# A change to a kernel

A Trainium2 kernel in raw Bass. Each change is traced through the code before it is run; then its result is given, and at the end why.

## The inputs

The reference program's inputs, by name, type and shape:

~~~text
x: float32 [8, 256, 1024]
itok_B_0_23: int32 [8]
itok_B_6_15: int32 [8]
L0_cond_W: float32 [1024, 1024]
L0_cond_b: float32 [1024]
L0_cond_lora_As: float32 [32, 1024, 16]
L0_cond_lora_Bs: float32 [32, 16, 1024]
L1_cond_base_weight: float32 [1024, 1024]
L1_cond_base_bias: float32 [1024]
L1_cond_lora_A_w: float32 [32, 16, 1024]
L1_cond_lora_B_w: float32 [32, 1024, 16]
~~~

## The kernel

This version passes the check below.

~~~python
from contextlib import ExitStack
import concourse.bass as bass
from concourse import mybir
F32 = mybir.dt.float32
F32R = mybir.dt.float32r
I32 = mybir.dt.int32
ALU = mybir.AluOpType
P = 128
HALF = 512
STAGE_SLOTS = 3
BANKS_D = 6
FIRST_M = 3
WARM = 13
DMA = 16
A11, A21, A12, A22, S1, S2, S3, S4 = range(8)
B11, B21, B22, T1, T2, T3, T4 = range(7)
def lora_pair(nc, xT, W0, W1T, A0, B0T, A1T, B1, b0, b1, idx0, idx1, out):
    B, _, _, QW = xT.shape
    D = W0.shape[0]
    KT = D // P
    KH = KT // 2
    T = 2 * P
    NH = D // HALF
    RK = A0.shape[-1]
    SLOTS = A0.shape[0]
    BR = B * RK
    assert BR == P and NH == 2 and QW == KH * P == HALF
    STACK = 6 * RK + 2
    AUX_ST = 3
    AA_W = KT * 4 * RK + 4 * RK
    TILES = [0, 4, 1, 5, 2, 6, 3, 7]
    SEQ = {0: 0, 4: 1, 1: 2, 5: 3, 2: 4, 6: 5, "r": 6, "c": 7, 3: 8, 7: 9}
    AUX = [0, 4, 1, "st", 5, 2, 6, 3, 7]
    with ExitStack() as ctx:
        def sb(name, shape, dt):
            return ctx.enter_context(nc.sbuf_tensor(name, shape, dt))
        def sem(name):
            return ctx.enter_context(nc.semaphore(name))
        w0_hi = sb("w0_hi", [P, KT, D], F32R)
        w0_lo = sb("w0_lo", [P, KT, D], F32R)
        w1 = sb("w1", [P, 2, KT * D], F32R)
        w1_hi = w1[:, 0, :].rearrange("p (k n) -> p k n", k=KT)
        w1_lo = w1[:, 1, :].rearrange("p (k n) -> p k n", k=KT)
        xa = sb("xa", [P, 2, 4, QW], F32R)
        a1 = sb("a1", [P, KT, 2 * BR], F32R)
        b0w = sb("b0w", [P, KT, 2 * BR + 32], F32R)
        aa = sb("aa", [P, 2, AA_W], F32R)
        c_rows = sb("c_rows", [32 + B, D], F32R)
        stage = sb("stage", [P, STAGE_SLOTS, 2 * D], F32)
        rows = sb("rows", [P, 4, HALF], F32)
        xr = sb("xr", [P, 4, QW], F32)
        g_all = sb("g_all", [P, KT, BR], F32)
        a0_raw = sb("a0_raw", [P, 2, KT * RK], F32)
        scratch = sb("scratch", [P, 2 * BR + 2], F32)
        s_t = sb("s_t", [P, BR], F32)
        h_sum = sb("h_sum", [2 * RK, T], F32)
        t_cols = sb("t_cols", [2 * RK, B], F32)
        ident = sb("ident", [P, P], F32)
        same_batch = sb("same_batch", [P, B, RK], F32)
        ones_b = sb("ones_b", [P, B], F32)
        b0_raw = sb("b0_raw", [P, KT], F32)
        t_sum = sb("t_sum", [P, 1], F32)
        idx = sb("idx", [1, 2 * B], I32)
        rb_dram = nc.dram_tensor("rb_rows", (B, STACK, D), F32, kind="Internal").ap()
        t_dram = nc.dram_tensor("t_sums", (BR, 1), F32, kind="Internal").ap()
        bias_sum = rows[:, 0:2, :].rearrange("p a n -> p (a n)")
        b1_raw = rows[:, 2:4, :].rearrange("p a n -> p (a n)")
        a1_raw = g_all[:, :, :].rearrange("p k n -> p (k n)")
        b0t_raw = b1_raw
        h_tmp = scratch[0:32, 0:T]
        r_hl = a1[:, :, :].rearrange("p k n -> p (k n)").rearrange("p (s n) -> p s n", s=2)
        rb = [r_hl[0:STACK, s, :] for s in range(2)]
        b0w_flat = b0w[:, :, :].rearrange("p k n -> p (k n)")
        b1_hl = b0w_flat[:, 0:2 * D].rearrange("p (s n) -> p s n", s=2)
        h_stack = [b0w_flat[:, s * T:(s + 1) * T] for s in range(2)]
        c_hl = [c_rows[32 * part:32 * part + B, :] for part in range(2)]
        t_raw = {t: stage[:, n, :].rearrange("p (k n) -> p k n", k=KH) for n, t in enumerate((T2, T3, T4))}
        def t_op(t, part, k):
            if t in (B11, T1):
                return (w0_hi, w0_lo)[part][:, k, (t == T1) * HALF:(t == T1) * HALF + HALF]
            if t in (B21, B22):
                return (w0_hi, w0_lo)[part][:, KH + k, (t == B22) * HALF:(t == B22) * HALF + HALF]
            at = ((t - T2) * KH + k) * HALF
            return w1[:, part, at:at + HALF]
        def t_whole(t, part):
            at = (t - T2) * KH * HALF
            return w1[:, part, at:at + KH * HALF]
        def x_op(j, part):
            if j <= A22:
                return xa[:, part, j, :]
            at = (3 * KH + j - S1) * HALF
            return w1[:, part, at:at + HALF]
        s_raw = {S1: rows[:, 0, :], S2: rows[:, 1, :], S3: xr[:, A21, :], S4: xr[:, A12, :]}
        def raw(j):
            return xr[:, j, :] if j <= A22 else s_raw[j]
        stage_q = stage[:, :, :].rearrange("p s (k n) -> p (s k) n", n=HALF)
        p1_c = [rows[:, 2, :], stage_q[:, 4, :]]
        c11 = [rows[:, 3, :], stage_q[:, 5, :]]
        u2 = [stage_q[:, 0, :], stage_q[:, 6, :]]
        u3 = [stage_q[:, 1, :], stage_q[:, 7, :]]
        u4 = [stage_q[:, 2, :], stage_q[:, 8, :]]
        c21, c22, c12 = u2, u3, u4
        banks = [ctx.enter_context(nc.psum_tensor(f"bank{i}", [P, HALF], F32)) for i in range(8)]
        X, Z, Y, V, W = (banks[i] for i in (2, 3, 4, 5, 0))
        w0_landed = [sem(f"w0_landed{s}") for s in range(STAGE_SLOTS)]
        warm_set = sem("warm_set")
        w1_landed = [sem(f"w1_landed{s}") for s in range(STAGE_SLOTS)]
        lora_landed = sem("lora_landed")
        b1_landed = sem("b1_landed")
        idx_landed = sem("idx_landed")
        b0_landed = sem("b0_landed")
        bias1_landed = sem("bias1_landed")
        x_landed = [sem(f"x_landed{j}") for j in range(4)]
        a0_landed = [sem(f"a0_landed{s}") for s in range(2)]
        bounced = sem("bounced")
        rb_landed = [sem(f"rb_landed{s}") for s in range(2)]
        stored = {q: sem(f"stored_{q}") for q in ("c11", "c12", "c21", "c22")}
        ident_made = sem("ident_made")
        masks_made = sem("masks_made")
        bias_zeroed = sem("bias_zeroed")
        diag_added = sem("diag_added")
        hi_made = sem("hi_made")
        lo_made = sem("lo_made")
        lora_hi = sem("lora_hi")
        lora_lo = sem("lora_lo")
        d_summed = sem("d_summed")
        top_copied = sem("top_copied")
        top_t1 = sem("top_t1")
        top_t1_hi = sem("top_t1_hi")
        bottom_hi = sem("bottom_hi")
        t2_made = sem("t2_made")
        t4_made = sem("t4_made")
        d_lo = {t: sem(f"d_lo_{t}") for t in (B11, T1, B21, B22)}
        t_hi = sem("t_hi")
        t_lo = sem("t_lo")
        aux_summed = sem("aux_summed")
        aux_copied = sem("aux_copied")
        aux_done = sem("aux_done")
        t_zeroed = sem("t_zeroed")
        t_bounced = sem("t_bounced")
        t_landed = sem("t_landed")
        bias_step = sem("bias_step")
        st_step = sem("st_step")
        r_summed = sem("r_summed")
        c_summed = sem("c_summed")
        rc_hi = sem("rc_hi")
        b1_hi_made = sem("b1_hi_made")
        c_hi_made = sem("c_hi_made")
        rc_lo = sem("rc_lo")
        ones_set = sem("ones_set")
        pad_set = sem("pad_set")
        aa_hi = sem("aa_hi")
        aa_ready = sem("aa_ready")
        op_hi = [sem(f"op_hi{j}") for j in range(8)]
        op_lo = [sem(f"op_lo{j}") for j in range(8)]
        s_made = {j: sem(f"s_made{j}") for j in (S1, S2, S3, S4)}
        h_summed = sem("h_summed")
        h_moved = sem("h_moved")
        h_added = sem("h_added")
        h_hi = sem("h_hi")
        h_ready = sem("h_ready")
        p_done = [sem(f"p_done{n}") for n in range(8)]
        z_full = sem("z_full")
        kept = {u: sem(f"kept_{u}") for u in ("p1", "u2", "u3", "u4")}
        made = {q: sem(f"made_{q}") for q in ("c11", "c12", "c21", "c22")}
        block = ctx.enter_context(nc.Block())
        LAST_USE = {A11: 1, A12: 2, S4: 3, A22: 4, S1: 5, S2: 6, S3: 7}
        def slot_uses(k):
            return k // STAGE_SLOTS + 1
        def splits(k):
            return 2 * k + 3
        def stage_w(k, which):
            return stage[:, k % STAGE_SLOTS, which * D:(which + 1) * D]
        def words(v):
            return v.bitcast(F32)
        def d_bank(what, h):
            return banks[(NH * SEQ[what] + h) % BANKS_D]
        @block.sync
        def _(sp):
            def load_x(b):
                for j in (A11, A21, A12, A22):
                    if b >= 1:
                        sp.wait_ge(op_lo[j], b)
                        for s in {A11: (S2, S3), A21: (S1, S3), A12: (S4,), A22: (S1,)}[j]:
                            sp.wait_ge(s_made[s], b)
                        if j in (A21, A12):
                            sp.wait_ge(op_lo[S3 if j == A21 else S4], b)
                    sp.dma_start(xr[:, j, :], xT[b, :, j, :]).then_inc(x_landed[j], DMA)
            def load_rb(b):
                if b >= 2:
                    sp.wait_ge(p_done[3], b - 1)
                    sp.wait_ge(p_done[4], b - 1)
                    sp.wait_ge(p_done[2], b - 1)
                    sp.wait_ge(z_full, b - 1)
                sp.dma_start(words(rb[b % 2]), rb_dram[b, :, :]).then_inc(rb_landed[b % 2], DMA)
            def store(b, q, h, name, tile):
                sp.wait_ge(made[name], b + 1)
                sp.dma_start(out[b * T + q * P:b * T + (q + 1) * P, h * HALF:(h + 1) * HALF], tile[b % 2]
                             ).then_inc(stored[name], DMA)
            for k in range(KT):
                s = k % STAGE_SLOTS
                if k >= STAGE_SLOTS:
                    sp.wait_ge(lo_made, splits(k - STAGE_SLOTS))
                sp.dma_start(stage_w(k, 0), W0[k * P:(k + 1) * P, :]).then_inc(w0_landed[s], DMA)
                sp.dma_start(stage_w(k, 1), W1T[k * P:(k + 1) * P, :]).then_inc(w1_landed[s], DMA)
                if k == 0:
                    sp.dma_start(idx[0:1, 0:B], idx0).then_inc(idx_landed, DMA)
                    sp.dma_start(idx[0:1, B:2 * B], idx1).then_inc(idx_landed, DMA)
                    sp.dma_start(b0_raw[:, :], b0).then_inc(b0_landed, DMA)
            sp.wait_ge(bias_zeroed, 1)
            sp.dma_start(bias_sum[0:1, :], b1).then_inc(bias1_landed, DMA)
            sp.wait_ge(lora_lo, 3)
            load_x(0)
            sp.wait_ge(aux_done, AUX_ST + 1)
            sp.dma_start(t_dram, t_sum[:, :]).then_inc(t_bounced, DMA)
            sp.wait_ge(t_zeroed, 1)
            sp.wait_ge(t_bounced, DMA)
            sp.dma_start(t_cols[RK:2 * RK, :], t_dram.rearrange("(b r) o -> r (b o)", r=RK),
                         allow_slow_non_contiguous=True).then_inc(t_landed, DMA)
            for n, (src, done) in enumerate(((r_hl, NH), (b1_hl, 2 * NH))):
                sp.wait_ge(rc_lo, done)
                for g, part in enumerate((0, 1, 0)):
                    at = (2 * g + n) * RK
                    sp.dma_start(rb_dram[:, at:at + RK, :], words(src[:, part, :])).then_inc(bounced, DMA)
            sp.wait_ge(rc_lo, 3 * NH)
            for part in range(2):
                sp.dma_start(rb_dram[:, 6 * RK + part, :], words(c_hl[part])).then_inc(bounced, DMA)
            sp.wait_ge(bounced, 8 * DMA)
            for b in range(2):
                load_rb(b)
            for b in range(B):
                if b + 1 < B:
                    load_x(b + 1)
                if 2 <= b + 1 < B:
                    load_rb(b + 1)
                store(b, 0, 0, "c11", c11)
                store(b, 1, 0, "c21", c21)
                store(b, 1, 1, "c22", c22)
                store(b, 0, 1, "c12", c12)
            for q in ("c11", "c12", "c21", "c22"):
                sp.wait_ge(stored[q], B * DMA)
        @block.gpsimd
        def _(pool):
            nc.gpsimd.memset(ident[:, :], 0.0).then_inc(ident_made, 1)
            pool.wait_ge(ident_made, 1)
            nc.gpsimd.affine_select(out=ident[:, :], in_=ident[:, :], compare_op=ALU.not_equal, fill=1.0, base=0,
                                    pattern=[[-1, P]], channel_multiplier=1).then_inc(ident_made, 1)
            nc.gpsimd.memset(ones_b[:, :], 1.0)
            nc.gpsimd.memset(same_batch[:, :, :], 1.0).then_inc(masks_made, 1)
            pool.wait_ge(masks_made, 1)
            nc.gpsimd.affine_select(out=same_batch[:, :, :], in_=same_batch[:, :, :], compare_op=ALU.is_ge, fill=0.0,
                                    base=0, pattern=[[-RK, B], [0, RK]], channel_multiplier=1).then_inc(masks_made, 1)
            pool.wait_ge(masks_made, 2)
            nc.gpsimd.affine_select(out=same_batch[:, :, :], in_=same_batch[:, :, :], compare_op=ALU.is_ge, fill=0.0,
                                    base=RK - 1, pattern=[[RK, B], [0, RK]], channel_multiplier=-1
                                    ).then_inc(masks_made, 1)
            def adapter(b):
                return pool.value_load(idx[0:1, bass.ds(b, 1)], min_val=0, max_val=SLOTS - 1)
            pool.wait_ge(idx_landed, 2 * DMA)
            with pool.Fori(0, B) as b:
                i0, i1 = adapter(b), adapter(b + B)
                pool.dma_start(a1_raw[:, bass.ds(b * BR, BR)],
                               A1T[bass.ds(i1, 1), :, :, :].rearrange("s p k r -> p (s k r)")).then_inc(lora_landed, DMA)
                pool.dma_start(b0t_raw[:, bass.ds(b * BR, BR)],
                               B0T[bass.ds(i0, 1), :, :, :].rearrange("s p k r -> p (s k r)")).then_inc(lora_landed, DMA)
            def load_a0(b):
                i0 = adapter(b)
                if b >= 2:
                    pool.wait_ge(aa_ready, b - 1)
                pool.dma_start(a0_raw[:, b % 2, :], A0[bass.ds(i0, 1), :, :, :].rearrange("s p k r -> p (s k r)")
                               ).then_inc(a0_landed[b % 2], DMA)
            load_a0(0)
            load_a0(1)
            pool.wait_ge(lora_lo, 3)
            for b in range(B):
                i1 = adapter(B + b)
                pool.dma_start(b1_raw[b * RK:(b + 1) * RK, :],
                               B1[bass.ds(i1, 1), :, :].rearrange("s r n -> (s r) n")).then_inc(b1_landed, DMA)
            for b in range(2, B):
                load_a0(b)
        @block.scalar
        def _(act):
            def high_w(k):
                act.wait_ge(diag_added, 2 * k + 1)
                nc.scalar.copy(w0_hi[:, :, k * P:(k + 1) * P],
                               stage_w(k, 0).rearrange("p (m c) -> p m c", m=KT)).then_inc(hi_made, 1)
                if k == 0:
                    act.wait_ge(w1_landed[0], DMA)
                    nc.scalar.copy(w1_hi[:, 0, HALF:D], stage_w(0, 1)[:, HALF:D]).then_inc(hi_made, 1)
                    act.wait_ge(diag_added, 2)
                    nc.scalar.copy(w1_hi[:, 0, 0:HALF], stage_w(0, 1)[:, 0:HALF]).then_inc(hi_made, 1)
                    return
                act.wait_ge(diag_added, 2 * k + 2)
                nc.scalar.copy(w1_hi[:, k, :], stage_w(k, 1)).then_inc(hi_made, 1)
            def high_lora():
                act.wait_ge(lora_landed, 2 * B * DMA)
                for src, to in ((a1_raw, a1), (b0t_raw, b0w)):
                    nc.scalar.copy(to[:, :, 0:BR].rearrange("p k (b r) -> p b k r", b=B),
                                   src.rearrange("p (b k r) -> p b k r", b=B, k=KT)).then_inc(lora_hi, 1)
                act.wait_ge(b0_landed, DMA)
                nc.scalar.copy(b0w[:, :, 2 * BR], b0_raw[:, :]).then_inc(lora_hi, 1)
            def aux_copy(j):
                act.wait_ge(aux_summed, j + 1)
                if j >= 1:
                    act.wait_ge(aux_done, j)
                n = 2 * BR + 2 if j == AUX_ST else BR
                nc.scalar.copy(scratch[:, 0:n], banks[6 + j % 2][:, 0:n]).then_inc(aux_copied, 1)
            def wait_summed(m):
                if TILES.index(m) >= FIRST_M:
                    act.wait_ge(d_summed, TILES.index(m) - FIRST_M + 1)
            def high_top(m):
                wait_summed(m)
                if m == 0:
                    act.wait_ge(lo_made, splits(KT - 1))
                a, b = d_bank(m, 0), d_bank(m, 1)
                nc.scalar.copy(t_raw[T4][:, m, :], a[:, :])
                nc.scalar.copy(w0_hi[:, m, 0:HALF], a[:, :]).then_inc(top_copied, 1)
                nc.scalar.copy(t_raw[T3][:, m, :], b[:, :]).then_inc(top_copied, 1)
                act.wait_ge(top_t1, m + 1)
                nc.scalar.copy(w0_hi[:, m, HALF:D], t_raw[T2][:, m, :]).then_inc(top_t1_hi, 1)
            def high_bottom(m):
                wait_summed(m)
                for h in range(NH):
                    nc.scalar.copy(w0_hi[:, m, h * HALF:(h + 1) * HALF], d_bank(m, h)[:, :]).then_inc(bottom_hi, 1)
            def high_x(j, b):
                if j <= A22:
                    act.wait_ge(x_landed[j], (b + 1) * DMA)
                else:
                    act.wait_ge(s_made[j], b + 1)
                if b >= 1:
                    if j == A21:
                        act.wait_ge(h_summed, b)
                    else:
                        act.wait_ge(p_done[LAST_USE[j]], b)
                    if j <= A22:
                        act.wait_ge(h_summed, b)
                nc.scalar.copy(x_op(j, 0), raw(j)).then_inc(op_hi[j], 1)
            def high_t(t):
                nc.scalar.copy(t_whole(t, 0), t_raw[t][:, :, :].rearrange("p k n -> p (k n)")).then_inc(t_hi, 1)
            def keep_p1(b):
                act.wait_ge(p_done[1], b + 1)
                if b == 1:
                    act.wait_ge(t_lo, 3)
                if b >= 2:
                    act.wait_ge(kept["u2"], b - 1)
                    act.wait_ge(kept["u3"], b - 1)
                nc.scalar.copy(p1_c[b % 2], X[:, :]).then_inc(kept["p1"], 1)
            def put_c11(b):
                act.wait_ge(p_done[2], b + 1)
                if b >= 2:
                    act.wait_ge(stored["c11"], (b - 1) * DMA)
                nc.scalar.copy(c11[b % 2], X[:, :]).then_inc(made["c11"], 1)
            for k in range(KT):
                high_w(k)
            high_lora()
            aux_copy(0)
            high_top(0)
            aux_copy(1)
            aux_copy(2)
            aux_copy(AUX_ST)
            aux_copy(4)
            high_bottom(4)
            high_top(1)
            high_bottom(5)
            aux_copy(5)
            high_top(2)
            aux_copy(6)
            high_bottom(6)
            aux_copy(7)
            aux_copy(8)
            for j in (A11, A21, A12, A22):
                high_x(j, 0)
            for h in range(NH):
                act.wait_ge(r_summed, h + 1)
                nc.scalar.mul(r_hl[:, 0, h * HALF:(h + 1) * HALF], d_bank("r", h)[:, :], 2.0).then_inc(rc_hi, 1)
            act.wait_ge(b1_landed, B * DMA)
            for h in range(NH):
                nc.scalar.copy(b1_hl[:, 0, h * HALF:(h + 1) * HALF], b1_raw[:, h * HALF:(h + 1) * HALF]
                               ).then_inc(b1_hi_made, 1)
            for h in range(NH):
                act.wait_ge(c_summed, h + 1)
                nc.scalar.copy(c_hl[0][:, h * HALF:(h + 1) * HALF], d_bank("c", h)[0:B, :]).then_inc(c_hi_made, 1)
            high_top(3)
            act.wait_ge(d_summed, KT - FIRST_M)
            for j in (S1, S4, S2):
                high_x(j, 0)
            high_bottom(7)
            act.wait_ge(t2_made, KH)
            high_t(T2)
            keep_p1(0)
            high_x(S3, 0)
            act.wait_ge(t4_made, KH)
            high_t(T4)
            high_t(T3)
            put_c11(0)
            for j in (A11, A21, A12, A22, S2, S1):
                high_x(j, 1)
            for b in range(1, B):
                if b == 1:
                    for j in (S4, S3):
                        high_x(j, 1)
                else:
                    high_x(S4, b)
                keep_p1(b)
                if b + 1 < B:
                    high_x(A11, b + 1)
                    high_x(A21, b + 1)
                    high_x(S2, b + 1)
                put_c11(b)
                if b + 1 < B:
                    high_x(A12, b + 1)
                    high_x(S1, b + 1)
                    high_x(S3, b + 1)
                    high_x(A22, b + 1)
        @block.vector
        def _(dve):
            def low_w(k):
                for which, landed in ((0, w0_landed), (1, w1_landed)):
                    dve.wait_ge(landed[k % STAGE_SLOTS], slot_uses(k) * DMA)
                    if k == 0 and which == 0:
                        dve.wait_ge(ident_made, 2)
                    block_k = stage_w(k, which)[:, k * P:(k + 1) * P]
                    nc.vector.tensor_tensor(block_k, block_k, ident[:, :], ALU.add).then_inc(diag_added, 1)
                dve.wait_ge(hi_made, splits(k - 1) + 1 if k else 1)
                nc.vector.tensor_tensor(w0_lo[:, :, k * P:(k + 1) * P],
                                        stage_w(k, 0).rearrange("p (m c) -> p m c", m=KT),
                                        w0_hi[:, :, k * P:(k + 1) * P], ALU.subtract).then_inc(lo_made, 1)
                if k == 0:
                    for n, h in enumerate((1, 0)):
                        cols = slice(h * HALF, (h + 1) * HALF)
                        dve.wait_ge(hi_made, n + 2)
                        nc.vector.tensor_tensor(w1_lo[:, 0, cols], stage_w(0, 1)[:, cols], w1_hi[:, 0, cols], ALU.subtract
                                                ).then_inc(lo_made, 1)
                    return
                dve.wait_ge(hi_made, splits(k))
                nc.vector.tensor_tensor(w1_lo[:, k, :], stage_w(k, 1), w1_hi[:, k, :], ALU.subtract
                                        ).then_inc(lo_made, 1)
            def low_lora():
                for n, (src, to) in enumerate(((a1_raw, a1), (b0t_raw, b0w))):
                    dve.wait_ge(lora_hi, n + 1)
                    nc.vector.tensor_tensor(to[:, :, BR:2 * BR].rearrange("p k (b r) -> p b k r", b=B),
                                            src.rearrange("p (b k r) -> p b k r", b=B, k=KT),
                                            to[:, :, 0:BR].rearrange("p k (b r) -> p b k r", b=B),
                                            ALU.subtract).then_inc(lora_lo, 1)
                dve.wait_ge(lora_hi, 3)
                nc.vector.tensor_tensor(b0w[:, :, 2 * BR + 1], b0_raw[:, :], b0w[:, :, 2 * BR],
                                        ALU.subtract).then_inc(lora_lo, 1)
            def g_add(j):
                dve.wait_ge(aux_copied, j + 1)
                nc.vector.tensor_tensor(g_all[:, AUX[j], :], banks[6 + j % 2][:, BR:2 * BR], scratch[:, 0:BR],
                                        ALU.add).then_inc(aux_done, 1)
            def low_top(m):
                a, b = d_bank(m, 0), d_bank(m, 1)
                dve.wait_ge(top_copied, 2 * m + 1)
                nc.vector.tensor_tensor(w0_lo[:, m, 0:HALF], a[:, :], w0_hi[:, m, 0:HALF], ALU.subtract
                                        ).then_inc(d_lo[B11], 1)
                dve.wait_ge(top_copied, 2 * m + 2)
                nc.vector.tensor_tensor(t_raw[T2][:, m, :], b[:, :], t_raw[T4][:, m, :], ALU.subtract
                                        ).then_inc(top_t1, 1)
                dve.wait_ge(top_t1_hi, m + 1)
                nc.vector.tensor_tensor(w0_lo[:, m, HALF:D], t_raw[T2][:, m, :], w0_hi[:, m, HALF:D], ALU.subtract
                                        ).then_inc(d_lo[T1], 1)
            def low_bottom(m):
                t = m - KH
                c, d = d_bank(m, 0), d_bank(m, 1)
                dve.wait_ge(bottom_hi, 2 * t + 2)
                dve.wait_ge(d_lo[T1], t + 1)
                nc.vector.tensor_tensor(t_raw[T2][:, t, :], d[:, :], t_raw[T2][:, t, :], ALU.subtract
                                        ).then_inc(t2_made, 1)
                nc.vector.tensor_tensor(t_raw[T3][:, t, :], d[:, :], t_raw[T3][:, t, :], ALU.subtract)
                nc.vector.tensor_tensor(w0_lo[:, m, HALF:D], d[:, :], w0_hi[:, m, HALF:D], ALU.subtract
                                        ).then_inc(d_lo[B22], 1)
                nc.vector.tensor_tensor(w0_lo[:, m, 0:HALF], c[:, :], w0_hi[:, m, 0:HALF], ALU.subtract
                                        ).then_inc(d_lo[B21], 1)
                dve.wait_ge(t2_made, t + 1)
                nc.vector.tensor_tensor(t_raw[T4][:, t, :], c[:, :], t_raw[T2][:, t, :], ALU.subtract
                                        ).then_inc(t4_made, 1)
            def bias_add(k):
                for n, part in enumerate((w1_hi, w1_lo)):
                    if 2 * k + n == 0:
                        dve.wait_ge(bias1_landed, DMA)
                    else:
                        dve.wait_ge(bias_step, 2 * k + n)
                    nc.vector.scalar_tensor_tensor(out=bias_sum, in0=part[:, k, :], scalar=b0_raw[:, k:k + 1],
                                                   in1=bias_sum, op0=ALU.mult, op1=ALU.add).then_inc(bias_step, 1)
            def low_x(j, b):
                dve.wait_ge(op_hi[j], b + 1)
                nc.vector.tensor_tensor(x_op(j, 1), raw(j), x_op(j, 0), ALU.subtract).then_inc(op_lo[j], 1)
            def sum_s1(b):
                dve.wait_ge(x_landed[A21], (b + 1) * DMA)
                dve.wait_ge(x_landed[A22], (b + 1) * DMA)
                if b >= 1:
                    dve.wait_ge(op_lo[S1], b)
                nc.vector.tensor_tensor(s_raw[S1], xr[:, A21, :], xr[:, A22, :], ALU.add).then_inc(s_made[S1], 1)
            def sum_s2(b):
                dve.wait_ge(x_landed[A11], (b + 1) * DMA)
                if b >= 1:
                    dve.wait_ge(op_lo[S2], b)
                dve.wait_ge(s_made[S1], b + 1)
                nc.vector.tensor_tensor(s_raw[S2], s_raw[S1], xr[:, A11, :], ALU.subtract).then_inc(s_made[S2], 1)
            def sum_s3(b):
                dve.wait_ge(op_lo[A21], b + 1)
                nc.vector.tensor_tensor(s_raw[S3], xr[:, A11, :], xr[:, A21, :], ALU.subtract).then_inc(s_made[S3], 1)
            def sum_s4(b):
                dve.wait_ge(op_lo[A12], b + 1)
                dve.wait_ge(s_made[S2], b + 1)
                nc.vector.tensor_tensor(s_raw[S4], xr[:, A12, :], s_raw[S2], ALU.subtract).then_inc(s_made[S4], 1)
            def low_t(n, t):
                dve.wait_ge(t_hi, n + 1)
                nc.vector.tensor_tensor(t_whole(t, 1), t_raw[t][:, :, :].rearrange("p k n -> p (k n)"), t_whole(t, 0),
                                        ALU.subtract).then_inc(t_lo, 1)
            def factors(b):
                s = b % 2
                to = aa[:, s, 0:KT * 4 * RK].rearrange("p (k c) -> p k c", k=KT)
                g = g_all[:, :, b * RK:(b + 1) * RK]
                a0 = a0_raw[:, s, :].rearrange("p (k r) -> p k r", k=KT)
                dve.wait_ge(a0_landed[s], (b // 2 + 1) * DMA)
                if b >= 2:
                    dve.wait_ge(h_summed, b - 1)
                nc.vector.tensor_copy(to[:, :, 0:RK], a0).then_inc(aa_hi, 1)
                nc.vector.tensor_copy(to[:, :, RK:2 * RK], g).then_inc(aa_hi, 1)
                dve.wait_ge(aa_hi, b * 2 + 2)
                nc.vector.tensor_tensor(to[:, :, 3 * RK:4 * RK], g, to[:, :, RK:2 * RK], ALU.subtract)
                nc.vector.tensor_tensor(to[:, :, 2 * RK:3 * RK], a0, to[:, :, 0:RK], ALU.subtract).then_inc(aa_ready, 1)
            def stack_h(b):
                s = b % 2
                bank = banks[6 + s]
                dve.wait_ge(h_summed, b + 1)
                nc.vector.tensor_copy(h_tmp, bank[2 * RK:4 * RK, 0:T]).then_inc(h_moved, 1)
                dve.wait_ge(h_moved, b + 1)
                if b == 0:
                    dve.wait_ge(t_landed, DMA)
                nc.vector.scalar_tensor_tensor(out=h_sum[:, :], in0=bank[0:2 * RK, 0:T], scalar=t_cols[:, b:b + 1],
                                               in1=h_tmp, op0=ALU.add, op1=ALU.add).then_inc(h_added, 1)
                dve.wait_ge(h_added, b + 1)
                if b >= 2:
                    dve.wait_ge(p_done[2], b - 1)
                    dve.wait_ge(p_done[3], b - 1)
                    dve.wait_ge(p_done[4], b - 1)
                    dve.wait_ge(z_full, b - 1)
                nc.vector.tensor_copy(h_stack[s][0:2 * RK, :], h_sum[:, :]).then_inc(h_hi, 1)
                nc.vector.tensor_copy(h_stack[s][2 * RK:4 * RK, :], h_sum[:, :]).then_inc(h_hi, 1)
                dve.wait_ge(h_hi, b * 2 + 2)
                nc.vector.tensor_tensor(h_stack[s][4 * RK:6 * RK, :], h_sum[:, :], h_stack[s][0:2 * RK, :],
                                        ALU.subtract).then_inc(h_ready, 1)
            def make_u2(b):
                dve.wait_ge(p_done[6], b + 1)
                dve.wait_ge(kept["p1"], b + 1)
                if b == 0:
                    dve.wait_ge(t_lo, 1)
                if b >= 2:
                    dve.wait_ge(stored["c21"], (b - 1) * DMA)
                nc.vector.tensor_tensor(u2[b % 2], Y[:, :], p1_c[b % 2], ALU.add).then_inc(kept["u2"], 1)
            def make_u4(b):
                dve.wait_ge(p_done[5], b + 1)
                if b >= 2:
                    dve.wait_ge(stored["c12"], (b - 1) * DMA)
                dve.wait_ge(kept["u2"], b + 1)
                nc.vector.tensor_tensor(u4[b % 2], Z[:, :], u2[b % 2], ALU.add).then_inc(kept["u4"], 1)
            def make_u3(b):
                dve.wait_ge(p_done[7], b + 1)
                if b >= 2:
                    dve.wait_ge(stored["c22"], (b - 1) * DMA)
                nc.vector.tensor_tensor(u3[b % 2], Y[:, :], p1_c[b % 2], ALU.add).then_inc(kept["u3"], 1)
            def put_c21(b):
                dve.wait_ge(p_done[4], b + 1)
                dve.wait_ge(kept["u3"], b + 1)
                dve.wait_ge(kept["u4"], b + 1)
                nc.vector.tensor_tensor(c21[b % 2], V[:, :], u3[b % 2], ALU.add).then_inc(made["c21"], 1)
            def put_c22(b):
                dve.wait_ge(z_full, b + 1)
                dve.wait_ge(made["c21"], b + 1)
                nc.vector.tensor_tensor(c22[b % 2], Z[:, :], u3[b % 2], ALU.add).then_inc(made["c22"], 1)
            def put_c12(b):
                dve.wait_ge(p_done[3], b + 1)
                dve.wait_ge(kept["u4"], b + 1)
                nc.vector.tensor_tensor(c12[b % 2], W[:, :], u4[b % 2], ALU.add).then_inc(made["c12"], 1)
            nc.vector.memset(xa[:, 0, 0, :].bitcast(F32), 0.0).then_inc(warm_set, 1)
            nc.vector.memset(bias_sum, 0.0).then_inc(bias_zeroed, 1)
            nc.vector.memset(t_cols[:, :], 0.0).then_inc(t_zeroed, 1)
            for s in range(2):
                nc.vector.memset(aa[:, s, KT * 4 * RK:AA_W].bitcast(F32), 0.0).then_inc(pad_set, 1)
            for k in range(KT):
                low_w(k)
            low_lora()
            g_add(0)
            low_top(0)
            g_add(1)
            g_add(2)
            dve.wait_ge(aux_copied, AUX_ST + 1)
            dve.wait_ge(masks_made, 3)
            nc.vector.tensor_tensor(s_t[:, :], scratch[:, 0:BR], scratch[:, BR:2 * BR], ALU.add).then_inc(st_step, 1)
            nc.vector.tensor_tensor(t_sum[:, :], scratch[:, 2 * BR:2 * BR + 1], scratch[:, 2 * BR + 1:2 * BR + 2],
                                    ALU.add).then_inc(aux_done, 1)
            dve.wait_ge(st_step, 1)
            nc.vector.tensor_tensor(s_t[:, :], s_t[:, :], same_batch[:, :, :].rearrange("p b r -> p (b r)"),
                                    ALU.mult).then_inc(st_step, 1)
            g_add(4)
            low_bottom(4)
            low_top(1)
            bias_add(0)
            bias_add(1)
            low_bottom(5)
            g_add(5)
            bias_add(2)
            bias_add(3)
            low_top(2)
            g_add(6)
            bias_add(4)
            bias_add(5)
            low_bottom(6)
            g_add(7)
            g_add(8)
            bias_add(6)
            bias_add(7)
            for j in (A11, A21, A12, A22):
                low_x(j, 0)
            for h in range(NH):
                cols = slice(h * HALF, (h + 1) * HALF)
                dve.wait_ge(rc_hi, h + 1)
                nc.vector.scalar_tensor_tensor(out=r_hl[:, 1, cols], in0=d_bank("r", h)[:, :], scalar=2.0,
                                               in1=r_hl[:, 0, cols], op0=ALU.mult, op1=ALU.subtract
                                               ).then_inc(rc_lo, 1)
            for h in range(NH):
                cols = slice(h * HALF, (h + 1) * HALF)
                dve.wait_ge(b1_hi_made, h + 1)
                nc.vector.tensor_tensor(b1_hl[:, 1, cols], b1_raw[:, cols], b1_hl[:, 0, cols], ALU.subtract
                                        ).then_inc(rc_lo, 1)
            for h in range(NH):
                cols = slice(h * HALF, (h + 1) * HALF)
                dve.wait_ge(c_hi_made, h + 1)
                nc.vector.tensor_tensor(c_hl[1][:, cols], d_bank("c", h)[0:B, :], c_hl[0][:, cols], ALU.subtract
                                        ).then_inc(rc_lo, 1)
            factors(0)
            factors(1)
            sum_s1(0)
            sum_s2(0)
            sum_s3(0)
            sum_s4(0)
            dve.wait_ge(bounced, 8 * DMA)
            for s in range(2):
                nc.vector.memset(h_stack[s][6 * RK:6 * RK + 2, :].bitcast(F32), 1.0).then_inc(ones_set, 1)
            low_top(3)
            low_x(S1, 0)
            low_x(S4, 0)
            low_bottom(7)
            stack_h(0)
            low_x(S2, 0)
            low_t(0, T2)
            low_x(S3, 0)
            low_t(1, T4)
            low_t(2, T3)
            make_u2(0)
            make_u4(0)
            for j in (A11, A21, A12, A22):
                low_x(j, 1)
            sum_s1(1)
            sum_s2(1)
            make_u3(0)
            low_x(S2, 1)
            put_c21(0)
            put_c22(0)
            put_c12(0)
            sum_s3(1)
            sum_s4(1)
            low_x(S1, 1)
            low_x(S4, 1)
            low_x(S3, 1)
            for b in range(1, B):
                if b >= 2:
                    low_x(S4, b)
                stack_h(b)
                if b + 1 < B:
                    factors(b + 1)
                    low_x(A11, b + 1)
                    low_x(A21, b + 1)
                make_u2(b)
                if b + 1 < B:
                    sum_s1(b + 1)
                    sum_s2(b + 1)
                    low_x(S2, b + 1)
                    sum_s3(b + 1)
                    low_x(A12, b + 1)
                    sum_s4(b + 1)
                make_u4(b)
                if b + 1 < B:
                    low_x(S1, b + 1)
                make_u3(b)
                if b + 1 < B:
                    low_x(S3, b + 1)
                put_c21(b)
                put_c22(b)
                if b + 1 < B:
                    low_x(A22, b + 1)
                put_c12(b)
        @block.tensor
        def _(pe):
            mm = nc.tensor.matmul
            def d_pass(m, h, k, left, right, start, stop):
                return mm(d_bank(m, h)[:, :], left[:, m, k * P:(k + 1) * P],
                          right[:, k, h * HALF:(h + 1) * HALF], start=start, stop=stop)
            def aux(j):
                m = AUX[j]
                if j >= 2:
                    pe.wait_ge(aux_done, j - 1)
                bank = banks[6 + j % 2]
                for k in range(KT):
                    cols = slice(k * P, (k + 1) * P)
                    if k == KT - 1:
                        mm(bank[:, 0:BR], w0_lo[:, m, cols], a1[:, k, 0:BR], start=False, stop=False)
                    last = mm(bank[:, 0:2 * BR], w0_hi[:, m, cols], a1[:, k, :], start=(k == 0), stop=(k == KT - 1))
                    if k < KT - 1:
                        mm(bank[:, 0:BR], w0_lo[:, m, cols], a1[:, k, 0:BR], start=False, stop=False)
                last.then_inc(aux_summed, 1)
            def d_tile(m):
                for h in range(NH):
                    for k in range(KT):
                        d_pass(m, h, k, w0_hi, w1_hi, k == 0, False)
                        d_pass(m, h, k, w0_hi, w1_lo, False, False)
                        last = d_pass(m, h, k, w0_lo, w1_hi, False, k == KT - 1)
                last.then_inc(d_summed, 1)
            pe.wait_ge(warm_set, 1)
            for _ in range(WARM):
                mm(banks[7][:, :], xa[:, 0, 0, 0:P], xa[:, 0, 0, :], start=True, stop=True)
            for n, h in enumerate((1, 0)):
                pe.wait_ge(hi_made, n + 2)
                for m in TILES[:FIRST_M]:
                    d_pass(m, h, 0, w0_hi, w1_hi, True, False)
            pe.wait_ge(lo_made, 1)
            for h in (1, 0):
                for m in TILES[:FIRST_M]:
                    d_pass(m, h, 0, w0_lo, w1_hi, False, False)
            for n, h in enumerate((1, 0)):
                pe.wait_ge(lo_made, n + 2)
                for m in TILES[:FIRST_M]:
                    d_pass(m, h, 0, w0_hi, w1_lo, False, False)
            for k in range(1, KT):
                pe.wait_ge(hi_made, splits(k))
                for m in TILES[:FIRST_M]:
                    for h in range(NH):
                        d_pass(m, h, k, w0_hi, w1_hi, False, False)
                pe.wait_ge(lo_made, splits(k))
                for m in TILES[:FIRST_M]:
                    for h in range(NH):
                        d_pass(m, h, k, w0_hi, w1_lo, False, False)
                        d_pass(m, h, k, w0_lo, w1_hi, False, k == KT - 1)
            pe.wait_ge(lora_lo, 3)
            for j in range(FIRST_M):
                aux(j)
            pe.wait_ge(aux_done, AUX_ST - 1)
            for k in range(KT):
                for n in range(2):
                    last = mm(banks[6 + AUX_ST % 2][:, 0:2 * BR + 2], a1[:, k, n * BR:(n + 1) * BR], b0w[:, k, 0:2 * BR + 2],
                              start=(k == 0 and n == 0), stop=(k == KT - 1 and n == 1))
            last.then_inc(aux_summed, 1)
            aux(4)
            pe.wait_ge(d_lo[B11], 1)
            pe.wait_ge(top_t1, 1)
            d_tile(5)
            aux(5)
            pe.wait_ge(t4_made, 1)
            d_tile(2)
            aux(6)
            pe.wait_ge(d_lo[B11], 2)
            pe.wait_ge(top_t1, 2)
            d_tile(6)
            aux(7)
            aux(8)
            pe.wait_ge(t4_made, 2)
            pe.wait_ge(st_step, 2)
            pe.wait_ge(b1_landed, B * DMA)
            for h in range(NH):
                cols = slice(h * HALF, (h + 1) * HALF)
                bank = d_bank("r", h)
                mm(bank[:, :], s_t[:, :], b1_raw[:, cols], start=True, stop=False)
                for k in range(KT):
                    hi, lo = b0w[:, k, 0:BR], b0w[:, k, BR:2 * BR]
                    mm(bank[:, :], hi, w1_hi[:, k, cols], start=False, stop=False)
                    mm(bank[:, :], hi, w1_lo[:, k, cols], start=False, stop=False)
                    last = mm(bank[:, :], lo, w1_hi[:, k, cols], start=False, stop=(k == KT - 1))
                last.then_inc(r_summed, 1)
            pe.wait_ge(d_lo[B11], 3)
            pe.wait_ge(top_t1, 3)
            pe.wait_ge(bias_step, 2 * KT)
            for h in range(NH):
                cols = slice(h * HALF, (h + 1) * HALF)
                bank = d_bank("c", h)
                mm(bank[0:B, :], ones_b[:, :], bias_sum[:, cols], start=True, stop=True).then_inc(c_summed, 1)
            pe.wait_ge(t4_made, 3)
            d_tile(3)
            pe.wait_ge(rc_lo, NH)
            d_tile(7)
            def product(b, x, t, bank, start):
                pe.wait_ge(op_lo[x], b + 1)
                for k in range(KH):
                    tok = slice(k * P, (k + 1) * P)
                    hi, lo = x_op(x, 0)[:, tok], x_op(x, 1)[:, tok]
                    mm(bank[:, :], hi, t_op(t, 0, k), start=(start and k == 0), stop=False, skip_group_check=not start)
                    mm(bank[:, :], hi, t_op(t, 1, k), start=False, stop=False, skip_group_check=not start)
                    last = mm(bank[:, :], lo, t_op(t, 0, k), start=False, stop=(k == KH - 1),
                              skip_group_check=not start)
                return last
            def ranks(b, q, h, bank):
                return mm(bank[:, :], h_stack[b % 2][0:STACK, q * P:(q + 1) * P], rb[b % 2][:, h * HALF:(h + 1) * HALF],
                          start=False, stop=True, skip_group_check=True)
            def h_product(b):
                s = b % 2
                pe.wait_ge(aa_ready, b + 1)
                for j in (A11, A21, A12, A22):
                    pe.wait_ge(op_lo[j], b + 1)
                if b >= 2:
                    pe.wait_ge(h_added, b - 1)
                for k in range(KT):
                    kh, tok = k // KH, slice(k % KH * P, (k % KH + 1) * P)
                    for part in range(2):
                        last = mm(banks[6 + s][:, 0:T], aa[:, s, k * 4 * RK:k * 4 * RK + P],
                                  xa[:, part, 2 * kh:2 * kh + 2, tok],
                                  start=(k == 0 and part == 0), stop=(k == KT - 1 and part == 1))
                last.then_inc(h_summed, 1)
            def p1(b):
                if b == 0:
                    pe.wait_ge(d_lo[B11], KH)
                    pe.wait_ge(rc_lo, 3 * NH)
                else:
                    pe.wait_ge(made["c11"], b)
                product(b, A11, B11, X, True).then_inc(p_done[1], 1)
            def p2(b):
                if b == 0:
                    pe.wait_ge(d_lo[B21], KH)
                pe.wait_ge(kept["p1"], b + 1)
                product(b, A12, B21, X, False)
                pe.wait_ge(h_ready, b + 1)
                pe.wait_ge(rb_landed[b % 2], (b // 2 + 1) * DMA)
                if b == 0:
                    pe.wait_ge(ones_set, 2)
                ranks(b, 0, 0, X).then_inc(p_done[2], 1)
            def p3(b):
                if b == 0:
                    pe.wait_ge(d_lo[B22], KH)
                    pe.wait_ge(t4_made, KH)
                else:
                    pe.wait_ge(made["c12"], b)
                product(b, S4, B22, W, True)
                ranks(b, 0, 1, W).then_inc(p_done[3], 1)
            def p4(b):
                if b == 0:
                    pe.wait_ge(t_lo, 2)
                else:
                    pe.wait_ge(made["c21"], b)
                product(b, A22, T4, V, True)
                ranks(b, 1, 0, V).then_inc(p_done[4], 1)
            def p5(b):
                if b == 0:
                    pe.wait_ge(d_lo[T1], KH)
                else:
                    pe.wait_ge(made["c22"], b)
                product(b, S1, T1, Z, True).then_inc(p_done[5], 1)
            def fill_z(b):
                pe.wait_ge(kept["u4"], b + 1)
                ranks(b, 1, 1, Z).then_inc(z_full, 1)
            def p6(b):
                if b == 0:
                    pe.wait_ge(t_lo, 1)
                else:
                    pe.wait_ge(kept["u3"], b)
                product(b, S2, T2, Y, True).then_inc(p_done[6], 1)
            def p7(b):
                if b == 0:
                    pe.wait_ge(t_lo, 3)
                pe.wait_ge(kept["u2"], b + 1)
                product(b, S3, T3, Y, False).then_inc(p_done[7], 1)
            pe.wait_ge(pad_set, 2)
            p1(0)
            h_product(0)
            p5(0)
            p2(0)
            p3(0)
            p6(0)
            p4(0)
            fill_z(0)
            p7(0)
            for b in range(1, B):
                p1(b)
                h_product(b)
                p6(b)
                p2(b)
                p5(b)
                p7(b)
                p4(b)
                fill_z(b)
                p3(b)
def kernel(x, itok_B_0_23, itok_B_6_15, L0_cond_W, L0_cond_b, L0_cond_lora_As, L0_cond_lora_Bs,
           L1_cond_base_weight, L1_cond_base_bias, L1_cond_lora_A_w, L1_cond_lora_B_w):
    import numpy as np
    import concourse.bacc as bacc
    from concourse.bass_utils import run_bass_kernel_spmd
    x = np.asarray(x)
    B, T, D = x.shape
    kt = D // P
    def by_partition(a, axis):
        a = np.asarray(a)
        a = np.moveaxis(a, axis, 1)
        a = a.reshape(a.shape[0], kt, P, *a.shape[2:])
        return np.moveaxis(a, 2, 1)
    xq = x.reshape(B, 2, P, 2, kt // 2, P).transpose(0, 5, 3, 1, 4, 2).reshape(B, P, 4, kt // 2 * P)
    ins = {
        "xT": xq,
        "W0": np.asarray(L0_cond_W),
        "W1T": np.asarray(L1_cond_base_weight).T,
        "A0": by_partition(L0_cond_lora_As, 1),
        "B0T": by_partition(L0_cond_lora_Bs, 2),
        "A1T": by_partition(L1_cond_lora_A_w, 2),
        "B1": np.asarray(L1_cond_lora_B_w).transpose(0, 2, 1),
        "b0": np.asarray(L0_cond_b).reshape(kt, P).T,
        "b1": np.asarray(L1_cond_base_bias).reshape(1, D),
        "idx0": np.asarray(itok_B_0_23).reshape(1, B),
        "idx1": np.asarray(itok_B_6_15).reshape(1, B),
    }
    nc = bacc.Bacc("TRN2", target_bir_lowering=False, num_devices=1, dynamic_dma_scratch_size=4096)
    arrays, args = {}, []
    for name, a in ins.items():
        a = np.ascontiguousarray(a)
        arrays[name] = a
        args.append(nc.dram_tensor(name, a.shape, mybir.dt.from_np(a.dtype), kind="ExternalInput").ap())
    out = nc.dram_tensor("out", (B * T, D), F32, kind="ExternalOutput").ap()
    lora_pair(nc, *args, out)
    r = run_bass_kernel_spmd(nc, [arrays], core_ids=[0])
    return r.results[0]["out"].reshape(B, T, D)
~~~

## The check

Each version is built for the chip and then run in the instruction-level simulator with its race detector on. The run must end, and the outputs must be finite and agree with the reference within bounds. A version can fail by a data race, a semaphore race, a deadlock, NaN or inf, wrong values, a read of memory that it has not written, or a refusal by the build. The simulator fills memory that was never written with NaN and refuses most reads of bytes that still belong to an earlier tile.

## Change 1, to the kernel above

~~~diff
--- before.py
+++ after.py
@@ -36,6 +36,9 @@
             return ctx.enter_context(nc.sbuf_tensor(name, shape, dt))
         def sem(name):
             return ctx.enter_context(nc.semaphore(name))
+        idx = sb("idx", [1, 2 * B], I32)
+        ones_b = sb("ones_b", [P, B], F32)
+        b0_raw = sb("b0_raw", [P, KT], F32)
         w0_hi = sb("w0_hi", [P, KT, D], F32R)
         w0_lo = sb("w0_lo", [P, KT, D], F32R)
         w1 = sb("w1", [P, 2, KT * D], F32R)
@@ -44,6 +47,8 @@
         xa = sb("xa", [P, 2, 4, QW], F32R)
         a1 = sb("a1", [P, KT, 2 * BR], F32R)
         b0w = sb("b0w", [P, KT, 2 * BR + 32], F32R)
+        t_cols = sb("t_cols", [2 * RK, B], F32)
+        t_sum = sb("t_sum", [P, 1], F32)
         aa = sb("aa", [P, 2, AA_W], F32R)
         c_rows = sb("c_rows", [32 + B, D], F32R)
         stage = sb("stage", [P, STAGE_SLOTS, 2 * D], F32)
@@ -54,13 +59,8 @@
         scratch = sb("scratch", [P, 2 * BR + 2], F32)
         s_t = sb("s_t", [P, BR], F32)
         h_sum = sb("h_sum", [2 * RK, T], F32)
-        t_cols = sb("t_cols", [2 * RK, B], F32)
         ident = sb("ident", [P, P], F32)
         same_batch = sb("same_batch", [P, B, RK], F32)
-        ones_b = sb("ones_b", [P, B], F32)
-        b0_raw = sb("b0_raw", [P, KT], F32)
-        t_sum = sb("t_sum", [P, 1], F32)
-        idx = sb("idx", [1, 2 * B], I32)
         rb_dram = nc.dram_tensor("rb_rows", (B, STACK, D), F32, kind="Internal").ap()
         t_dram = nc.dram_tensor("t_sums", (BR, 1), F32, kind="Internal").ap()
         bias_sum = rows[:, 0:2, :].rearrange("p a n -> p (a n)")
@@ -74,6 +74,7 @@
         b1_hl = b0w_flat[:, 0:2 * D].rearrange("p (s n) -> p s n", s=2)
         h_stack = [b0w_flat[:, s * T:(s + 1) * T] for s in range(2)]
         c_hl = [c_rows[32 * part:32 * part + B, :] for part in range(2)]
+        bias_part = [stage[:, n, 3 * HALF:4 * HALF] for n in range(3)]
         t_raw = {t: stage[:, n, :].rearrange("p (k n) -> p k n", k=KH) for n, t in enumerate((T2, T3, T4))}
         def t_op(t, part, k):
             if t in (B11, T1):
@@ -139,6 +140,7 @@
         t_zeroed = sem("t_zeroed")
         t_bounced = sem("t_bounced")
         t_landed = sem("t_landed")
+        bias_scaled = sem("bias_scaled")
         bias_step = sem("bias_step")
         st_step = sem("st_step")
         r_summed = sem("r_summed")
@@ -276,6 +278,14 @@
                 i1 = adapter(B + b)
                 pool.dma_start(b1_raw[b * RK:(b + 1) * RK, :],
                                B1[bass.ds(i1, 1), :, :].rearrange("s r n -> (s r) n")).then_inc(b1_landed, DMA)
+            pool.wait_ge(bias1_landed, DMA)
+            for n in range(4 * KT):
+                cols = slice(n % 2 * HALF, (n % 2 + 1) * HALF)
+                pool.wait_ge(bias_scaled, n + 1)
+                if n >= 2:
+                    pool.wait_ge(bias_step, n - 1)
+                nc.gpsimd.tensor_tensor(bias_sum[:, cols], bias_sum[:, cols], bias_part[n % 3], ALU.add
+                                        ).then_inc(bias_step, 1)
             for b in range(2, B):
                 load_a0(b)
         @block.scalar
@@ -318,6 +328,12 @@
                 nc.scalar.copy(t_raw[T3][:, m, :], b[:, :]).then_inc(top_copied, 1)
                 act.wait_ge(top_t1, m + 1)
                 nc.scalar.copy(w0_hi[:, m, HALF:D], t_raw[T2][:, m, :]).then_inc(top_t1_hi, 1)
+            def bias_scale(k):
+                for n in range(4):
+                    part, cols = (w1_hi, w1_lo)[n // 2], slice(n % 2 * HALF, (n % 2 + 1) * HALF)
+                    if 4 * k + n >= 3:
+                        act.wait_ge(bias_step, 4 * k + n - 2)
+                    nc.scalar.mul(bias_part[(4 * k + n) % 3], part[:, k, cols], b0_raw[:, k:k + 1]).then_inc(bias_scaled, 1)
             def high_bottom(m):
                 wait_summed(m)
                 for h in range(NH):
@@ -361,15 +377,23 @@
             aux_copy(4)
             high_bottom(4)
             high_top(1)
+            bias_scale(0)
+            bias_scale(1)
             high_bottom(5)
             aux_copy(5)
+            bias_scale(2)
+            bias_scale(3)
             high_top(2)
             aux_copy(6)
+            bias_scale(4)
+            bias_scale(5)
             high_bottom(6)
             aux_copy(7)
             aux_copy(8)
             for j in (A11, A21, A12, A22):
                 high_x(j, 0)
+            bias_scale(6)
+            bias_scale(7)
             for h in range(NH):
                 act.wait_ge(r_summed, h + 1)
                 nc.scalar.mul(r_hl[:, 0, h * HALF:(h + 1) * HALF], d_bank("r", h)[:, :], 2.0).then_inc(rc_hi, 1)
@@ -475,14 +499,6 @@
                 dve.wait_ge(t2_made, t + 1)
                 nc.vector.tensor_tensor(t_raw[T4][:, t, :], c[:, :], t_raw[T2][:, t, :], ALU.subtract
                                         ).then_inc(t4_made, 1)
-            def bias_add(k):
-                for n, part in enumerate((w1_hi, w1_lo)):
-                    if 2 * k + n == 0:
-                        dve.wait_ge(bias1_landed, DMA)
-                    else:
-                        dve.wait_ge(bias_step, 2 * k + n)
-                    nc.vector.scalar_tensor_tensor(out=bias_sum, in0=part[:, k, :], scalar=b0_raw[:, k:k + 1],
-                                                   in1=bias_sum, op0=ALU.mult, op1=ALU.add).then_inc(bias_step, 1)
             def low_x(j, b):
                 dve.wait_ge(op_hi[j], b + 1)
                 nc.vector.tensor_tensor(x_op(j, 1), raw(j), x_op(j, 0), ALU.subtract).then_inc(op_lo[j], 1)
@@ -598,21 +614,13 @@
             g_add(4)
             low_bottom(4)
             low_top(1)
-            bias_add(0)
-            bias_add(1)
             low_bottom(5)
             g_add(5)
-            bias_add(2)
-            bias_add(3)
             low_top(2)
             g_add(6)
-            bias_add(4)
-            bias_add(5)
             low_bottom(6)
             g_add(7)
             g_add(8)
-            bias_add(6)
-            bias_add(7)
             for j in (A11, A21, A12, A22):
                 low_x(j, 0)
             for h in range(NH):
@@ -781,7 +789,7 @@
                 last.then_inc(r_summed, 1)
             pe.wait_ge(d_lo[B11], 3)
             pe.wait_ge(top_t1, 3)
-            pe.wait_ge(bias_step, 2 * KT)
+            pe.wait_ge(bias_step, 4 * KT)
             for h in range(NH):
                 cols = slice(h * HALF, (h + 1) * HALF)
                 bank = d_bank("c", h)
~~~

### Trace

1. The diff, hunk by hunk. Constants: `QW == KH * P == HALF` gives KH = 4, KT = 8, D = 1024. The host's `A1T` copy of BR words per batch gives KT·RK = 128, so RK = 16 and B = 8.
- Hunks 1–3: `idx`, `ones_b`, `b0_raw`, `t_cols` and `t_sum` are allocated earlier, with the same shapes.
- Hunk 4: new views `bias_part[n] = stage[:, n, 1536:2048]`, n = 0..2.
- Hunk 5: new semaphore `bias_scaled`.
- Hunk 6: GpSimd waits for `bias1_landed`, then makes 32 adds into halves of `bias_sum`, waiting on `bias_scaled` and `bias_step` and incrementing `bias_step`.
- Hunk 7: `bias_scale(k)` on ScalarE reads `w1_hi`, `w1_lo` and `b0_raw`, and writes `bias_part`.
- Hunk 8: eight `bias_scale` calls in the ScalarE stream.
- Hunks 9–10: `bias_add` and its eight calls leave VectorE.
- Hunk 11: TensorE waits for `bias_step` 32 instead of 16.

2. Space. Bytes per partition: 32768·2 + 65536 + 16384 + 8192 + 9216 + 4608 + 4096 + 24576 + 8192·2 + 4096 + 1024 + 1032 + 512 + 1024 + 512 + 512 + 32·3 + 4 + 64 = 223404. The limit is about 220 KiB (229376 − 4096). The set of tensors is unchanged and about 1.7 KiB is left for padding. Every size is a multiple of 4, so element alignment holds. The semaphores go from 106 to 107.

3. Legality. The GpSimd add has three fp32 SBUF operands of [128, 512] and no PSUM operand. The ScalarE multiply takes a [128,1] pointer, which the Trainium skill ("ScalarE: Activation LUTs") allows as a scale. Whether ScalarE may read a float32r input the Trainium skill does not say; the verdict does not rest on it.

4. Does `bias_part` clash with other users of `stage`? It is `t_raw[T2/T3/T4][:, 3, :]`. The last weight reads of `stage` end with `lo_made` 17, and `high_top(0)` holds `act.wait_ge(lo_made, splits(KT - 1))` ahead of `bias_scale(0)`. Column block 3 is next written in `high_top(3)`, which follows `act.wait_ge(c_summed, h + 1)`. That matmul follows `pe.wait_ge(bias_step, 4 * KT)`. `low_top(3)` waits for `top_copied` 7 and 8. Both sides of the borrowing are fenced.

5. The rotation, with i = 4k + n.
- i = 0: ScalarE writes part 0 with no wait. GpSimd waits `bias_scaled` ≥ 1 and adds to half 0.
- i = 2: part 2, half 0. GpSimd waits `bias_step` ≥ 1, the add of i = 0, the previous writer of that half.
- i = 3: part 0 again. ScalarE waits `bias_step` ≥ 1, the reader of part 0.
- i = 17: part 2. ScalarE waits ≥ 15 (add 14 read part 2); GpSimd waits ≥ 16 (add 15 wrote half 1).
- i = 31: part 1. ScalarE waits ≥ 29, GpSimd waits ≥ 30, and the count ends at 32.
Since 4k is even, `n % 2` names the same half on both engines. Each half receives the hi and lo product for each k, the same sum as before.

6. First reads. `bias_sum` is zeroed by VectorE, `sp.wait_ge(bias_zeroed, 1)` precedes the DMA of `b1`, and GpSimd waits for `bias1_landed`. `b0_raw` is covered by `act.wait_ge(b0_landed, DMA)` in `high_lora`, and `w1_lo` by `lo_made` 17. Later overwrites: `high_x(S1, 0)` writes `w1` after the `c_summed` wait, the VectorE writes of `w1` follow `op_hi` or `t_hi`, and `sum_s1(0)` writes `rows[:, 0, :]` after `c_hi_made`. Each has a line behind it.

7. Can a cycle form? GpSimd reaches its loop after `lora_lo` 3 and the `B1` DMAs. `bias_scale(7)` stands behind `high_bottom(6)`, `aux_copy(8)` and `high_x(j, 0)`, which need `d_tile(6)`, `aux(8)` and `load_x(0)`. All of these precede TensorE's wait for 32 or do not depend on it. `load_a0(2)` is needed only by `factors(2)`. The streams run through.

8. Waits removed with `bias_add`. One is `bias1_landed`, moved to GpSimd. The others are VectorE's waits on its own `bias_step`, the last ones (13 to 15 counted after `g_add(8)` was issued, from `bias_add(6)` on) falling between `g_add(8)` and `factors(0)`. TensorE's wait for 16 was also a wait on VectorE work issued after `g_add(8)`; it now names only GpSimd.

9. What leaned on those waits in the middle of the stream? `low_bottom(5)` and `low_bottom(6)` keep `d_lo[T1]` and `t2_made`. `low_top(2)` keeps `top_copied` and `top_t1_hi`. `g_add` keeps `aux_copied`. The "c" banks 2 and 3, last read by `low_top(2)`, keep `d_lo[B11]` 3 and `top_t1` 3. Nothing is lost there.

10. Is `g_add(8)` still ordered before `factors(0)`? It writes `g_all[:, 7, :]` and raises `aux_done` to 9. `factors(0)` runs `tensor_copy(to[:, :, RK:2 * RK], g)` with `g = g_all[:, :, 0:16]`, row 7 included. The waits on `aux_done` reach 8 on ScalarE (`aux_copy(8)`), 7 on TensorE and 4 on the sync queue; none reaches 9. VectorE's waits between the write and the read are:
- `op_hi[j]`: ScalarE has seen `aux_done` 8 and `x_landed`.
- `rc_hi`: through `r_summed`, TensorE has seen `t4_made` 2 and `aux_done` 7; through `bias_step`, GpSimd has seen `lora_lo` 3 and `bias_zeroed`.
- `b1_hi_made`: adds only `b1_landed`.
- `c_hi_made`: through `c_summed`, `d_lo[B11]` 3 and `top_t1` 3, both from `low_top(2)`, earlier than `g_add(8)`.
- `a0_landed[0]`: a DMA issued before GpSimd's `lora_lo` wait.
No chain passes through `g_add(8)` or a later VectorE instruction. The first self-wait, `aa_hi` 2, comes after the read.

11. Does program order close it? The Trainium skill ("VectorE: DVE Perf Modes") warns that the drain between Vector instructions is no visibility fence for a read after a write on the same engine, and that the vendor's compiler puts a semaphore there. It also reports that one intervening instruction hid the stale read in a measurement, and eleven stand between the two here. That is spacing, not an ordering edge, so the values may come out right while the pair remains unordered. Rows 0–6 of `g_all` are covered by `aux_done` 8 through `op_hi`; row 7 is exposed.

12. Remaining readers near `g_add(8)`. `h_product(0)` rewrites bank 6 after `aa_ready` 1 and `op_lo`, and `stack_h(0)` rewrites `scratch` after `h_summed` 1, both from later VectorE work. These hold.

13. Weighing. The new ScalarE–GpSimd pipeline is ordered and counts correctly, and no cycle or space fault appears. The missing edge from `g_add(8)` to the copy of `g` in `factors(0)` is absent on every schedule. A refusal of the float32r read on ScalarE would come earlier but has no printed support. The forecast is a data race on `g_all[:, 7, 0:16]`, with a pass possible only if spaced accesses on one engine are accepted as ordered.

Verdict before the run: it fails with a data race (chance of passing: 20 in 100).

### Result

The version failed with a data race.

~~~text
RaceCondition: Single-core race (core 0)
READ(g_all) without proper synchronization with prior op WRITE(g_all) which is DVE instruction #76, but this READ is only synchronized with DVE instructions through #75.
Prior Instruction I-1294 : DVE TensorTensor wait:S[aux_copied]>=9 out=[dt.float32@g_all_set+896:[[1024, 128], [1, 128]]] in=[dt.float32@bank6_set+128:[[512, 128], [1, 128]], dt.float32@scratch_set:[[258, 128], [1, 128]]] op=AluOpType.add  update:S[aux_done]++1
Current Instruction I-1317 : DVE TensorCopy out=[dt.float32r@aa_set+16:[[1152, 128], [64, 8], [1, 16]]] in=[dt.float32@g_all_set:[[1024, 128], [128, 8], [1, 16]]]  update:S[aa_hi]++1
~~~

## Trying a fix

Steps 10 and 11 found this. I-1294 is `g_add(8)`, raising `aux_done` to 9; I-1317 is the copy of `g` in `factors(0)`, synchronized only through DVE #75. The repair is to supply a VectorE wait for `aux_done` 9 before that copy, the first reader.

~~~diff
--- before.py
+++ after.py
@@ -532,4 +532,6 @@
                 a0 = a0_raw[:, s, :].rearrange("p (k r) -> p k r", k=KT)
                 dve.wait_ge(a0_landed[s], (b // 2 + 1) * DMA)
+                if b == 0:
+                    dve.wait_ge(aux_done, KT + 1)
                 if b >= 2:
                     dve.wait_ge(h_summed, b - 1)
~~~

Eight calls of `g_add` and the `t_sum` addition raise `aux_done` to 9, which is `KT + 1`. All nine increments precede the wait in the VectorE stream, so no cycle forms, and no later increment exists. Later calls of `factors` inherit the edge. The remaining risk is a second fault behind this one, in the bias pipeline or in another edge that left with `bias_add`; the traced users of `stage`, `w1` and `rows` appear ordered. Chance of passing: 88 in 100.

The patched version passed the check.

The pass confirms that a VectorE wait for `aux_done` 9 closes the reported pair and that the check finds no second fault behind it; the patched version was not run on a chip. It cures the fault and keeps the whole change. The wait also holds the copy of `a0`, which does not need it; directly before the copy of `g`, or right after `g_add(8)`, it would order the pair too. Nor must the wait be on `aux_done`: a VectorE wait before the copy for an increment of a VectorE instruction issued after `g_add(8)`, such as `rc_lo` 6, would also do.

## Why change 1 failed

The message points to the rule: a read on VectorE needs a semaphore chain from the write, or from a later compute instruction or drain of the writing engine, even when both are on the same engine, where an explicit drain between them serves too. In the passing kernel `bias_add(6)` and `bias_add(7)` supplied it, since their waits for `bias_step` 13 to 15 counted VectorE instructions issued after `g_add(8)`.

The Trainium skill ("VectorE: DVE Perf Modes") measured that one intervening Vector instruction removed such a stale read. Its model also holds an instruction whose output changes quadrant until earlier ones finish, as the write to `c_hl[1]` at partition 32 does. Likely only the checker objects; not run on a chip.

The trace in hindsight. Step 10 decided it: it named the pair and showed that waits on `aux_done` stop at 8, 7 and 4. Step 8 found the lost waits that had covered it.

The result settles the doubt of steps 11 and 13: the checker does not accept eleven instructions of spacing as order. The build accepted the float32r read on ScalarE, which step 3 left open, and the allocation, whose padding step 2 assumed would fit. The patched version keeps the ScalarE–GpSimd rotation of steps 4 to 7 and passes in the simulator.

To carry over. When a change moves work off an engine, list that engine's removed waits and, for each earlier write on it, look for a remaining chain of waits that starts at the writer or at a later compute instruction or drain of its engine and reaches the next read; if that read is on the same engine, an explicit drain between them serves too. The chain may use any semaphore and may pass through other engines. The last producer of a series deserves the first look, since waits of the form `j` or `j - 1` may stop short of it.
